# A change to a kernel

A Trainium2 kernel in Tile. Each change is traced through the code before it is run; then its result is given, and at the end why.

## The inputs

From the reference program:

~~~python
kernel_name = 'mk_recurrent_d1_jaxref_r2_9564ea'
_drawn_inputs = setup_inputs
def setup_inputs(seed: int=0):
    np.random.seed(seed)
    _w = jnp.asarray
    def _L0_attn_setup():
        import jax, jax.numpy as jnp
        import numpy as np
        D_MODEL = 1024
        N_HEADS = 16
        HEAD_DIM = D_MODEL // N_HEADS
        SCALE = HEAD_DIM ** (-0.5)
        key = jax.random.key(seed)
        ks = jax.random.split(key, 9)
        B, L, D = (4, 2048, D_MODEL)
        s = 1.0 / np.sqrt(D)
        inp = {'x': jax.random.normal(ks[0], (B, L, D), dtype=jnp.float32)}
        inp['Wq'] = jax.random.normal(ks[1], (D, D), dtype=jnp.float32) * s
        inp['bq'] = jnp.zeros((D,), dtype=jnp.float32)
        inp['Wk'] = jax.random.normal(ks[2], (D, D), dtype=jnp.float32) * s
        inp['bk'] = jnp.zeros((D,), dtype=jnp.float32)
        inp['Wv'] = jax.random.normal(ks[3], (D, D), dtype=jnp.float32) * s
        inp['bv'] = jnp.zeros((D,), dtype=jnp.float32)
        inp['Wo'] = jax.random.normal(ks[4], (D, D), dtype=jnp.float32) * s
        inp['bo'] = jnp.zeros((D,), dtype=jnp.float32)
        return inp
    _L0_attn_in = _L0_attn_setup()
    def _L0_ffn_setup():
        import jax, jax.numpy as jnp
        import numpy as np
        E = 8
        K = 2
        CAP = 256
        H = 1024
        F = 4096
        key = jax.random.key(seed)
        ks = jax.random.split(key, 6)
        inp = {'hidden_states': jax.random.normal(ks[0], (2, 512, H), jnp.float32), 'router_w': jax.random.normal(ks[1], (E, H), jnp.float32) * (0.01 / np.sqrt(H)), 'w1': jax.random.normal(ks[2], (F, H), jnp.float32) * (1.0 / np.sqrt(H)), 'b1': jax.random.normal(ks[3], (F,), jnp.float32) * 0.01, 'w2': jax.random.normal(ks[4], (H, F), jnp.float32) * (1.0 / np.sqrt(F)), 'b2': jax.random.normal(ks[5], (H,), jnp.float32) * 0.01}
        return inp
    _L0_ffn_in = _L0_ffn_setup()
    _d = {'L0_attn_x': _L0_attn_in['x'], 'L0_attn_Wq': _L0_attn_in['Wq'], 'L0_attn_bq': _L0_attn_in['bq'], 'L0_attn_Wk': _L0_attn_in['Wk'], 'L0_attn_bk': _L0_attn_in['bk'], 'L0_attn_Wv': _L0_attn_in['Wv'], 'L0_attn_bv': _L0_attn_in['bv'], 'L0_attn_Wo': _L0_attn_in['Wo'], 'L0_attn_bo': _L0_attn_in['bo'], 'L0_ffn_router_w': _L0_ffn_in['router_w'], 'L0_ffn_w1': _L0_ffn_in['w1'], 'L0_ffn_b1': _L0_ffn_in['b1'], 'L0_ffn_w2': _L0_ffn_in['w2'], 'L0_ffn_b2': _L0_ffn_in['b2']}
    _x0 = _d['L0_attn_x']
    _d['L0_attn_x'] = jax.random.normal(jax.random.fold_in(jax.random.key(seed), 1), (4, 1024, 1024), dtype=_x0.dtype)
    del _x0
    return _d
def setup_inputs(seed=0):
    import zlib
    import numpy as np
    out = dict(_drawn_inputs(seed))
    spreads = {'L0_attn_bq': (0.0, 0.432),
     'L0_attn_bk': (0.0, 0.333),
     'L0_attn_bv': (0.0, 0.1),
     'L0_attn_bo': (0.0, 2.0)}
    factors = {'L0_ffn_b1': 8.0, 'L0_ffn_b2': 8.0}
    for name, (base, spread) in spreads.items():
        noise = np.random.default_rng([zlib.crc32(name.encode()), seed]).standard_normal(out[name].shape)
        drawn = base * np.exp(spread * noise) if base else spread * noise
        out[name] = jnp.asarray(drawn.astype(out[name].dtype))
    for name, factor in factors.items():
        out[name] = (out[name] * factor).astype(out[name].dtype)
    return out
~~~

## The kernel

This version passes the check below. Parts that the changes do not touch are left out, as marked.

~~~python
from contextlib import ExitStack
import concourse.bass as bass
import concourse.tile as tile
from concourse import mybir
from concourse._compat import with_exitstack
from concourse.masks import make_identity, make_upper_triangular
F32 = mybir.dt.float32
F32R = mybir.dt.float32r
BF16 = mybir.dt.bfloat16
I32 = mybir.dt.int32
AF = mybir.ActivationFunctionType
ALU = mybir.AluOpType
AX = mybir.AxisListType
PSUM = bass.MemoryType.PSUM
DRAM = bass.MemoryType.DRAM
P = 128
NT = 4096
D = 1024
NF = 4096
NE = 8
CAP = 256
NSEL = NE * CAP
HEAD = NSEL + CAP
L = 1024
BT = 512
NJ = BT // P
DC = D // P
NQ = 4
SQ = 32
NA = P // SQ
FQ = D // NA
NB = BT // SQ
KC = 2
NK = DC // KC
NC = NT // P
EPS = 1e-5
NXIN = 4
TP = 2 * BT
NP = NSEL // TP
AHEAD = 3
# ... lines 41 to 57 left out
):
    nc = tc.nc
    cp = ctx.enter_context(tc.tile_pool(name="const", bufs=1))
    dp = ctx.enter_context(tc.tile_pool(name="dp", bufs=1, space=DRAM))
    big = ctx.enter_context(tc.tile_pool(name="big", bufs=2))
    early = ctx.enter_context(tc.tile_pool(name="early", bufs=1))
    ht = early.tile([P, 4, BT], F32, name="ht")
    first = ctx.enter_context(ExitStack())
    gone = ctx.enter_context(ExitStack())
    kp = first.enter_context(tc.tile_pool(name="kp", bufs=1))
    wp = first.enter_context(tc.tile_pool(name="wp", bufs=AHEAD))
    tp = first.enter_context(tc.tile_pool(name="tp", bufs=2))
    xp = gone.enter_context(tc.tile_pool(name="xp", bufs=2, side="right"))
    wrp = gone.enter_context(tc.tile_pool(name="wrp", bufs=AHEAD, side="right"))
    trp = first.enter_context(tc.tile_pool(name="trp", bufs=2, space=PSUM))
    mmp = first.enter_context(tc.tile_pool(name="mmp", bufs=4, space=PSUM))
    xnd = dp.tile([nt, D], F32, name="xnd")
    kvs = dp.tile([nt, D], F32, name="kvs")
    lst = dp.tile([nt, 2], I32, name="lst")
    xtd = [dp.tile([7 * 2 * P, 4 * BT], F32, name=f"xtd_{p}") for p in range(NP)]
    ident = kp.tile([P, P], F32, name="ident")
    make_identity(nc, ident)
    tri = kp.tile([P, P], BF16, name="tri")
    make_upper_triangular(nc, tri, val=1.0, diag=True)
    ones_b = kp.tile([P, P], BF16, name="ones_b")
    nc.gpsimd.memset(ones_b, 1.0)
    ones = kp.tile([P, BT], F32, name="ones")
    nc.gpsimd.memset(ones, 1.0)
    mhalf = kp.tile([P, 1], F32, name="mhalf")
    nc.gpsimd.memset(mhalf, -0.5)
    acol = cp.tile([P, 1], F32, name="acol")
    for a in range(NA):
        nc.gpsimd.memset(acol[a * SQ : (a + 1) * SQ], float(a))
    ssum = kp.tile([2 * NE, NE], F32, name="ssum")
# ... lines 92 to 94 left out
    x0 = big.tile([P, 2, NJ, D], F32, tag="xt", name="x0")
    for j in range(NJ):
        nc.sync.dma_start(x0[:, 0, j], x[j * P : (j + 1) * P, :])
    lg = kp.tile([P, NE, NC], F32, name="lg")
    carry = kp.tile([P, 6 * DC], F32, name="carry")[:, :DC]
    def load_piece(src, n):
        wr = wrp.tile([P, DC, P], F32, tag="wr", name=f"wr_{n}")
        nc.sync.dma_start(wr, src)
        return wr
    def split_piece(pool, wr, n):
        ws = pool.tile([P, 2, DC, P], F32R, tag="ws", name=f"ws_{n}")
        split((ws[:, 0], ws[:, 1]), wr)
        return ws
    class Stream:
        def __init__(self, pool, ahead, srcs, name):
            self.pool, self.ahead, self.srcs, self.name = pool, ahead, srcs, name
            self.loaded, self.split, self.used = [], [], 0
        def load(self, upto):
            while len(self.loaded) < min(upto, len(self.srcs)):
                n = f"{self.name}{len(self.loaded)}"
                self.loaded.append(load_piece(self.srcs[len(self.loaded)], n))
        def prepare(self, upto):
            while len(self.split) < min(upto, len(self.srcs)):
                j = len(self.split)
                self.load(j + 1)
                self.split.append(split_piece(self.pool, self.loaded[j], f"{self.name}{j}"))
        def next(self, ahead=None):
            i = self.used
            self.used += 1
            self.prepare(i + (ahead or self.ahead))
            self.load(i + 2 * self.ahead - 1)
            return self.split[i]
    def products(ps, ws, mv, c0=0, c1=BT):
        for k in range(DC):
            nc.tensor.matmul(ps, ws[:, 0, k], mv[:, 0, k, c0:c1], start=k == 0, stop=False)
            nc.tensor.matmul(ps, ws[:, 0, k], mv[:, 1, k, c0:c1], start=False, stop=False)
            nc.tensor.matmul(ps, ws[:, 1, k], mv[:, 0, k, c0:c1], start=False, stop=k == DC - 1)
    def split(dst, src):
        nc.scalar.copy(dst[0], src)
        nc.vector.tensor_tensor(dst[1], src, dst[0].bitcast(F32), ALU.subtract)
    def apart(ins, group):
        tc.declare_no_dep(ins.ins, group=group, reason="rows of their own")
        tc.add_to_no_dep_group(group, ins.ins)
    tasks = []
    def put(items, at=0, every=1):
        for i, stages in enumerate(items):
            for k, stage in enumerate(stages, at + i * every):
                while len(tasks) <= k:
                    tasks.append([])
                if stage:
                    tasks[k].append(stage)
    def step():
        if tasks:
            for t in tasks.pop(0):
                t()
    def finish():
        while tasks:
            step()
    def moments(xin, n):
        st = tp.tile([P, 2, 6], F32, tag="st", name=f"st_{n}")
        for h in range(2):
            nc.vector.bn_stats(st[:, h], xin[:, h * 512 : (h + 1) * 512])
        mv = tp.tile([P, 2], F32, tag="mv", bufs=3, name=f"mv_{n}")
        nc.vector.bn_aggr(mv, st)
        ve = tp.tile([P, 1], F32, tag="ve", bufs=3, name=f"ve_{n}")
        nc.vector.tensor_scalar(ve, mv[:, 1:2], EPS, None, ALU.add)
        r = tp.tile([P, 1], F32, tag="r", bufs=3, name=f"r_{n}")
        nc.gpsimd.tensor_tensor(r, ve, mhalf, ALU.pow)
        return mv, ve, r
    def normed(xin, mv, ve, r, n, xn=None):
        t = tp.tile([P, 1], F32, tag="nt", name=f"nt_{n}")
        nc.vector.scalar_tensor_tensor(t, r, r, ve, ALU.mult, ALU.mult)
        nc.vector.tensor_scalar(t, t, -0.5, 1.5, ALU.mult, ALU.add)
        nc.vector.tensor_tensor(r, r, t, ALU.mult)
        if xn is None:
            xn = xp.tile([P, D], F32, tag="xn", name=f"xn_{n}")
        nc.vector.tensor_scalar(xn, xin, mv[:, 0:1], r, ALU.subtract, ALU.mult)
        return xn
    def by_quarter(rows_ap, r0, n, c0=0, w=FQ):
        return [
            rows_ap[r0 : r0 + n * SQ, a * FQ + c0 : a * FQ + c0 + w].rearrange(
                "(b j) f -> j b f", j=SQ
            )
            for a in range(NA)
        ]
    def part_of(t, a):
        return t[a * SQ : (a + 1) * SQ]
    in_order = [False]
    def in_turn(ins):
        if not in_order[0]:
            tc.keep_in_program_order(ins)
    def turned(dst, g):
        t = nc.vector.transpose(
            dst.rearrange("p c (b j) -> p b c j", j=SQ),
            g.rearrange("p (b c i) -> p b c i", b=NA, i=SQ),
        )
        in_turn(t)
    def columns(xt, c0, c1):
        w = xt.shape[-1]
        return slice(c0 % w, c0 % w + c1 - c0)
    def into_xt(xt, j, pt):
        cols = columns(xt, j * P, (j + 1) * P)
        split((xt[:, 0, :, cols], xt[:, 1, :, cols]), pt)
    def turn_rows(xt, j, g, n):
        pt = trp.tile([P, DC, P], F32, tag="tr", name=f"pt_{n}")
        turned(pt, g)
        into_xt(xt, j, pt)
    def by_chunk(t, order):
        return t.rearrange(f"p ({order} i) -> p a c i", a=NA, c=DC)
    def first_items(xt):
        def item(j):
            t = {}
            xj, nj = x0[:, 0, j], x0[:, 1, j]
            def stats():
                t["m"] = moments(xj, f"0_{j}")
            def turn():
                pt = trp.tile([P, DC, P], F32, tag="tr", name=f"pt_0_{j}")
                for c in range(DC):
                    nc.tensor.transpose(pt[:, c], nj[:, c * P : (c + 1) * P], ident)
                into_xt(xt, j, pt)
            def norm():
                normed(by_chunk(xj, "a c"), *t["m"], f"0_{j}", by_chunk(nj, "c a"))
            return stats, norm, turn
        return [item(j) for j in range(NJ)]
    def prep_item(xt, b, j, store):
# ... lines 220 to 222 left out
        def rows_in():
            t["x"] = xp.tile([P, D], F32, tag="xin", bufs=NXIN, name=f"xin_{n}")
            nc.sync.dma_start(t["x"], x[r0 : r0 + P, :])
        def stats():
            if store:
                nc.sync.dma_start(out[r0 : r0 + P, :], t["x"])
            t["m"] = moments(t["x"], n)
        def norm():
            t["n"] = normed(t["x"], *t["m"], n)
        def norm_out():
            nc.sync.dma_start(xnd[r0 : r0 + P, :], t["n"])
        def norm_in():
            g = xp.tile([P, D], F32, tag="xin", bufs=NXIN, name=f"xg_{n}")
            for a, src in enumerate(by_quarter(xnd, r0, NA)):
                nc.sync.dma_start(part_of(g, a).rearrange("p (b f) -> p b f", b=NA), src)
            t["g"] = g
# ... lines 239 to 242 left out
    def router(xt, b, j0, j1):
        w = (j1 - j0) * P
        cols = columns(xt, j0 * P, j1 * P)
        pl = mmp.tile([P, BT], F32, tag="mm", name=f"pl_{b}_{j0}")[:, :w]
# ... lines 247 to 252 left out
        lt = tp.tile([2 * NE, BT], F32, tag="t512", bufs=5, name=f"lt_{b}_{j0}")
        nc.scalar.copy(lt[:, :w], pl[: 2 * NE])
        def total():
            pr = mmp.tile([P, NJ, NE], F32, tag="mm", name=f"pr_{b}_{j0}")
            for j in range(j1 - j0):
                nc.tensor.matmul(pr[:, j], lt[:, j * P : (j + 1) * P], ssum, start=True, stop=True)
            nc.vector.tensor_copy(
                lg[:, :, b * NJ + j0 : b * NJ + j1],
                pr[:, : j1 - j0].rearrange("p j e -> p e j"),
            )
        return total
    def router_item(xt, b, j0=0, j1=NJ):
        t = {}
        def logits():
            t["total"] = router(xt, b, j0, j1)
        return [logits, lambda: t["total"]()]
    def put_block(xt, b, at, j0=0, j1=NJ, store=True):
        for j, k in zip(range(j0, j1), at):
            put([prep_item(xt, b, j, store)], k)
        put([router_item(xt, b, j0, j1)], at[j1 - j0 - 1] + 8)
    def elu1(ps, bcol, n, w):
        kb = tp.tile([P, BT], F32, tag="t512", bufs=5, name=f"kb_{n}")[:, :w]
        nc.scalar.activation(kb, ps, AF.Identity, bias=bcol)
        ex = tp.tile([P, BT], F32, tag="t512", bufs=5, name=f"ex_{n}")[:, :w]
        nc.vector.tensor_scalar(ex, kb, 0.0, None, ALU.min)
        nc.scalar.activation(ex, ex, AF.Exp)
        step()
        nc.vector.scalar_tensor_tensor(kb, kb, 1.0, ex, ALU.add, ALU.max)
        return kb
    stores = []
    def store_sums(**queue):
        while stores:
            stores.pop(0)(**queue)
    class Part:
        def __init__(self, xt, b, c0=0, c1=BT):
            self.xt, self.b, self.c0, self.c1 = xt, b, c0, c1
            self.w, self.r0 = c1 - c0, b * BT + c0
            self.x0 = columns(xt, c0, c1).start
            self.nb = self.w // SQ
        def chunk(self, e):
            self.n = f"{self.b}_{self.c0}_{e}"
            self.ps = [
                mmp.tile([P, BT], F32, tag="mm", name=f"p{a}_{self.n}")[:, : self.w]
                for a in "kv"
            ]
        def products(self, i, ws, c0=0, c1=None):
            c1 = self.w if c1 is None else c1
            products(self.ps[i][:, c0:c1], ws, self.xt, self.x0 + c0, self.x0 + c1)
        def keys(self, e):
            self.ph = elu1(self.ps[0], bk[:, e : e + 1], self.n, self.w)
        def sums(self, e, end=False):
# ... lines 304 to 307 left out
            ks = tp.tile([P, BT], F32, tag="t512", bufs=5, name=f"ks_{self.n}")[:, :w]
# ... lines 309 to 314 left out
            if c == 0:
                tag, bufs, nb = ("ke", 1, self.nb) if end else ("kr", 2, NB)
                self.rows = kq.tile(
# ... lines 318 to 322 left out
            if c == DC // 2 - 1:
                def store(t=self.rows[:, : self.nb], queue=nc.scalar):
                    for a, dst in enumerate(by_quarter(kvs, r0, self.nb, h * FQ // 2, FQ // 2)):
                        queue.dma_start(dst, part_of(t, a).rearrange("p b c i -> p b (c i)"))
# ... lines 327 to 357 left out
    def routing(rp, ncol):
        def t3(name, dt=F32):
            return rp.tile([P, NE, ncol], dt, name=f"{name}_{ncol}")
        def t2(name, dt=F32):
            return rp.tile([P, ncol], dt, name=f"{name}_{ncol}")
        def over_e(a):
            return a.rearrange("p e c -> p c e")
        def wide(a):
            return a.unsqueeze(1).to_broadcast([P, NE, ncol])
# ... lines 367 to 372 left out
        oh = rp.tile([P, NE, 2, ncol], BF16, name=f"oh_{ncol}")
        ohf = oh.rearrange("p e k c -> p (e k c)")
        keep_on = rp.tile([P, NE, 2 * ncol], F32, name=f"keep_on_{ncol}")
        rank = t3("rank")
        work = rp.tile([P, NE, 2, ncol], F32, name=f"work_{ncol}")
        row = rp.tile([P, ncol, 2], I32, name=f"row_{ncol}")
        slot = t2("slot", I32)
        def constants():
            nc.gpsimd.iota(
                rank, pattern=[[-1, NE], [0, ncol]], base=NE, channel_multiplier=0,
                allow_small_or_imprecise_dtypes=True,
            )
            nc.gpsimd.iota(tid_i, pattern=[[P, ncol]], base=0, channel_multiplier=1)
            nc.gpsimd.tensor_copy(tid, tid_i)
            nc.gpsimd.memset(keep_on, 1.0)
            nc.gpsimd.memset(keep_on[:, :, 0:1], 0.0)
# ... lines 389 to 409 left out
        def places():
            pp = mmp.tile([P, 512], F32, tag="mm", name=f"pp_{ncol}")[:, :w]
            nc.tensor.matmul(pp, tri, ohf, start=True, stop=True)
            pa = mmp.tile([P, 512], F32, tag="mm", name=f"pa_{ncol}")[:, :w]
            nc.tensor.matmul(pa, ones_b, ohf, start=True, stop=True)
            cnt = rp.tile([P, NE], F32, name=f"cnt_{ncol}")
# ... lines 416 to 419 left out
            inc = rp.tile([P, w], F32, name=f"inc_{ncol}")
# ... lines 421 to 435 left out
        def slots():
            p2 = mmp.tile([P, 2, ncol], F32, tag="mm", name=f"p2_{ncol}")
# ... lines 438 to 449 left out
        def scatters():
            for c in range(ncol):
                apart(
                    nc.gpsimd.indirect_dma_start(
                        out=lst,
                        out_offset=bass.IndirectOffsetOnAxis(ap=slot[:, c : c + 1], axis=0),
                        in_=row[:, c],
                        in_offset=None,
                    ),
                    f"lst{ncol}",
                )
        return [constants, best, places, slots, scatters]
    def new_xt(n):
        return big.tile([P, 2, DC, BT], F32R, tag="xt", name=f"xt_{n}")
    class Slots:
        def __init__(self, s):
            self.s = s
            self.it = cp.tile([P, NJ, 2], I32, name=f"it_{s}")
            self.half = cp.tile([P, 2, NJ], I32, name=f"half_{s}")
            self.raw = cp.tile([P, NB, 1], I32, name=f"raw_{s}")
            self.at = cp.tile([P, NB, 1], I32, name=f"at_{s}")
            self.eighth = cp.tile([P, 2, NB], I32, name=f"eighth_{s}")
        def places(self):
            rows_ap = lst[self.s * BT : (self.s + 1) * BT, :]
            for a in range(NA):
                in_turn(
                    nc.gpsimd.dma_start(
                        part_of(self.raw, a),
                        rows_ap[:, 0:1].rearrange("(b j) w -> j b w", j=SQ),
                    )
                )
            in_turn(
                nc.gpsimd.tensor_scalar(self.at, self.raw, float(NA), acol, ALU.mult, ALU.add)
            )
        def load(self):
            rows_ap = lst[self.s * BT : (self.s + 1) * BT, :]
            in_turn(nc.gpsimd.dma_start(self.it, rows_ap.rearrange("(j p) w -> p j w", p=P)))
            for h in range(2):
                nc.gpsimd.tensor_scalar(
                    self.eighth[:, h], self.at[:, :, 0], 2.0, float(h), ALU.mult, ALU.add
                )
                nc.gpsimd.tensor_scalar(
                    self.half[:, h], self.it[:, :, 0], 2.0, float(h), ALU.mult, ALU.add
                )
        def weight(self, j):
            return self.it.bitcast(F32)[:, j, 1:2]
        def quarters(self, g, src, j):
            for b in range(NA):
                gather(
                    g[:, b * FQ : (b + 1) * FQ],
                    src.rearrange("n (a f) -> (n a) f", a=NA),
                    self.at[:, j * NA + b],
                )
        def eighths(self, g, src, h, j):
            for b in range(NA):
                gather(
                    g[:, b * P : (b + 1) * P],
                    src.rearrange("n (a h f) -> (n a h) f", a=NA, h=2),
                    self.eighth[:, h, j * NA + b : j * NA + b + 1],
                )
    def gather(dst, src, idx):
        in_turn(
            nc.gpsimd.indirect_dma_start(
                out=dst,
                out_offset=None,
                in_=src,
                in_offset=bass.IndirectOffsetOnAxis(ap=idx, axis=0),
            )
        )
# ... lines 519 to 521 left out
            def fetch():
                for i in range(2):
                    g[i] = buf(f"g{p}_{j}_{i}")
                    slots[2 * p + i].quarters(g[i], xnd, j)
            def turn():
                for i in range(2):
                    r = buf(f"x{p}_{j}_{i}")
                    turned(r.rearrange("p (c t) -> p c t", c=DC), g[i])
                    v[0, i], v[1, i] = r[:, :BT], r[:, BT:]
            def out_of(i, src):
                o = buf(f"o{p}_{j}_{i}")
                oh = o.bitcast(F32R).rearrange("p (u h k t) -> h p u k t", u=2, h=2, k=2)
                split((oh[0], oh[1]), src.rearrange("p (u k t) -> p u k t", u=2, k=2))
                dst = xtd[p].rearrange("(i u p) (s t) -> i u p s t", i=7, u=2, s=4)[i - 1]
                for u, ou in enumerate(o.rearrange("p (u s t) -> u p s t", u=2, s=4)):
                    nc.gpsimd.dma_start(dst[u, :, :, j * P : (j + 1) * P], ou)
            def plain():
                out_of(1, v[0, 0])
                out_of(2, v[1, 0])
            def sums():
                t = buf(f"t{p}_{j}")
                v["t1"], v["t2"] = t[:, :BT], t[:, BT:]
                nc.vector.tensor_tensor(v["t1"], v[0, 1], v[0, 0], ALU.subtract)
                nc.vector.tensor_tensor(v["t2"], v[1, 1], v["t1"], ALU.subtract)
                out_of(6, v["t2"])
            def sums2():
                nc.vector.tensor_tensor(v[0, 1], v[1, 1], v[0, 1], ALU.subtract)
                nc.vector.tensor_tensor(v[1, 0], v[1, 0], v["t2"], ALU.subtract)
                out_of(7, v[0, 1])
                out_of(5, v["t1"])
            def rest():
                out_of(4, v[1, 0])
                out_of(3, v[1, 1])
            return fetch, turn, plain, sums, sums2, rest
        return [item(j) for j in range(NJ)]
    def kv_srcs(blocks):
        return [w[e] for _ in range(blocks) for e in range(DC) for w in (wk, wv)]
# ... lines 559 to 561 left out
    stream = Stream(wp, AHEAD, srcs, "w")
    stream.load(2)
    bs = cp.tile([P, 3 * DC + NF // P], F32, name="bs")
    nc.sync.dma_start(bs, bias)
    bq, bk, bv = (bs[:, i * DC : (i + 1) * DC] for i in range(3))
    b1 = bs[:, 3 * DC :]
    rw_raw = kp.tile([P, DC, NE], F32, name="rw_raw")
    nc.sync.dma_start(rw_raw, rw)
    rws = kp.tile([P, DC, 2 * NE], F32R, name="rws")
    def store_x0():
        for j in range(NJ):
            nc.sync.dma_start(out[j * P : (j + 1) * P, :], x0[:, 0, j])
    def store_n0(j):
        xn = xp.tile([P, D], F32, tag="xn", name=f"n0_{j}")
        nc.vector.tensor_copy(by_chunk(xn, "a c"), by_chunk(x0[:, 1, j], "c a"))
        nc.sync.dma_start(xnd[j * P : (j + 1) * P, :], xn)
    order = {mybir.EngineType.PE, mybir.EngineType.DVE, mybir.EngineType.Activation}
    kq = first.enter_context(tc.tile_pool(name="kq", bufs=2))
    slots = [Slots(s) for s in range(NSEL // BT)]
    def chosen_items():
        def item(i, j):
            g = xp.tile([P, D], F32, tag="xin", bufs=NXIN, name=f"gx_{i}_{j}")
            def turn():
                turned(
                    work[:, 2 * i : 2 * i + 2, :, j * P : (j + 1) * P].rearrange(
                        "p h c t -> p (h c) t"
                    ),
                    g,
                )
            slots[i].quarters(g, xnd, j)
            return turn
        return [lambda i=i, j=j: item(i, j) for i in range(2) for j in range(NJ)]
    def chosen_sums():
        nc.vector.tensor_tensor(work[:, 2], work[:, 3], work[:, 2], ALU.subtract)
        nc.vector.tensor_tensor(ht, work[:, 2], work[:, 0], ALU.add)
    def left_quarter(dst, src, i, j):
        nc.sync.dma_start(
            dst.rearrange("p m (k f) -> p m k f", k=4),
            src[4 * i : 4 * i + 4, :, 4 * j : 4 * j + 4].rearrange("m p k f -> p m k f"),
        )
    later = {}
    uid = [0]
    def name(n):
        uid[0] += 1
        return f"{n}_{uid[0]}"
    class Unit:
        def __init__(self, side, i):
            pool = later["fu" if (i + 1) % 3 < 2 else "fp"]
            self.t = pool.tile(
                [P, 2, 2 * BT], F32R, tag=f"{side}{(i + 1) % 3}", name=name(side)
            )
        def cast(self, src):
            self.src = src
            shape = dict(a=src.shape[1])
            self.parts = [self.t[:, h].rearrange("p (a f) -> p a f", **shape) for h in range(2)]
            nc.scalar.copy(self.parts[0], src)
        def low(self):
            nc.vector.tensor_tensor(
                self.parts[1], self.src, self.parts[0].bitcast(F32), ALU.subtract
            )
    def by_chunks(t):
        return [t[:, 2 * u : 2 * u + 2] for u in range(2)]
    def by_blocks(t):
        return [t[:, :, u * 2 * P : (u + 1) * 2 * P] for u in range(2)]
    raw = [early.tile([P, 4, BT], F32, name=f"raw_{i}") for i in range(2)]
    begun = {"a": [], "b": []}
    def room_for_units():
        gone.close()
        later["fu"] = ctx.enter_context(
            tc.tile_pool(name="fu", bufs=1, side="right", reuse_waits="tile")
        )
    def first_units():
        for side, parts in (("a", by_blocks(raw[0])), ("b", by_chunks(work[:, 0]))):
            for u in range(2):
                begun[side].append(Unit(side, 2 + u))
                begun[side][u].cast(parts[u])
        for u in range(2):
            for side in "ab":
                begun[side][u].low()
    with tc.manual_schedule(engines=order), tc.tile_pool(name="rp", bufs=1) as rp:
        xt = new_xt("0")
# ... lines 643 to 649 left out
        def router_weights():
            split((rws[:, :, 0:NE], rws[:, :, NE : 2 * NE]), rw_raw)
        xh = None
        for b in range(nhead):
# ... lines 654 to 658 left out
            if b < nhead - 1:
                nxt = new_xt(f"{b + 1}")
                put_block(nxt, b + 1, (0, 1, 2, 4) if b == nhead - 2 else (0, 2, 4, 6))
            if b == nhead - 3 and chead:
                xh = kp.tile([P, 2, DC, BT // 2], F32R, name="xh")
# ... lines 664 to 670 left out
            if b == nhead - 1:
# ... lines 672 to 679 left out
                work = big.tile([P, 4, NK, BT], F32, tag="xt", name="work")
# ... lines 681 to 683 left out
                for at in (16, 18, 19, 20, 22, 23, 25, 26):
                    put([[lambda: turns.pop(0)()]], at=at // half)
                put([[chosen_sums]], at=27 // half)
                put([[sl.places] for sl in slots[2:]], at=28 // half)
                put([[sl.load] for sl in slots], at=28 // half)
                put([[lambda i=i: left_quarter(raw[i], w1, i, 0)] for i in range(2)])
            kv_block(parts, stream, list(turn[2:]) if b == 0 else [], b == nhead - 1)
            if b < nhead - 1:
                xt = nxt
        finish()
    store_sums(queue=nc.gpsimd)
    first.close()
    sp = ctx.enter_context(tc.tile_pool(name="sp", bufs=9, reuse_waits="tile"))
    sp.tile([P, 2 * P], F32, tag="room", bufs=1, name="room")
    fp = ctx.enter_context(tc.tile_pool(name="fp", bufs=1, reuse_waits="tile"))
    later["fp"] = fp
    fps = ctx.enter_context(tc.tile_pool(name="fps", bufs=2, space=PSUM, reuse_waits="tile"))
    bq1, nbq = (cp.tile([P, DC], F32, name=n) for n in ("bq1", "nbq"))
    nc.gpsimd.tensor_scalar(bq1, bq, 1.0, None, ALU.add)
    nc.gpsimd.tensor_scalar(nbq, bq, -1.0, None, ALU.mult)
    PHASES = ("load", "pre", "cast0", "evac", "low0", "add", "cast1", "low1", "post", "raw")
    hooks = {}
    plan = []
    def on(n, phase, f):
        hooks.setdefault((n, phase), []).append(f)
    def quarter(n, pool=fp):
        return pool.tile([P, 4, BT], F32, name=n)
    raw += [quarter(f"raw_{i}") for i in range(2, 5)]
    hid = big.tile([P, 4, NK, BT], F32, tag="xt", name="hid")
    hq = {(i, j): hid[:, 2 * i + j] for i in range(2) for j in range(2)}
    hq["t"] = ht
    yq = {(i, j): work[:, 2 * i + j] for i in range(2) for j in range(2)}
    yq[0] = quarter("y0")
    def small(n):
        return sp.tile([P, D], F32, tag="s4", name=name(n))
    def sub(dst, a, b):
        nc.vector.tensor_tensor(dst, a, b, ALU.subtract)
    def plus(dst, a, b):
        nc.vector.tensor_tensor(dst, a, b, ALU.add)
    def whole(t):
        return t.rearrange("p a f -> p (a f)")
    def of_chunks(t):
        v = t.rearrange("p h (k f) -> p h k f", k=2)
        return lambda h, k, m: v[:, h, k, m * P : (m + 1) * P]
    def of_blocks(t):
        v = t.rearrange("p h (m k f) -> p h m k f", m=4, k=2)
        return lambda h, k, m: v[:, h, m, k]
    def all_chunks(t):
        v = t.rearrange("p h (k f) -> p h k f", k=2)
        return lambda h, k: v[:, h, k]
    def built(n, side, src, halves, view):
        units = plan_at(n)[side]
        plan_at(n)[side + "view"] = view
        if n == 1:
            units.update(enumerate(begun[side]))
            return
        for u in range(2):
            def cast(u=u):
                x = Unit(side, 2 * n + u)
                x.cast(halves(src())[u])
                units[u] = x
            on(n - 1, f"cast{u}", cast)
            on(n - 1, f"low{u}", lambda u=u: units[u].low())
    def fetched(n, p, i):
        units = plan_at(n)["b"]
        def load():
            src = tokens(p, i)
            for u in range(2):
                x = units[u] = Unit("b", 2 * n + u)
                nc.sync.dma_start(flat(x), src[u])
        on(n - 1, "load", load)
        plan_at(n)["bview"] = all_chunks
    def tokens(p, i):
        return xtd[p].rearrange("(i u p) f -> i u p f", i=7, u=2)[i - 1]
    def flat(x):
        return x.t.bitcast(F32).rearrange("p h f -> p (h f)")
    def plan_at(n):
        while len(plan) < n:
            plan.append({"a": {}, "b": {}})
        return plan[n - 1]
    def multiply(n):
        s = plan_at(n)
        if s["first"]:
            s["ps"][0] = fps.tile([P, 4, BT], F32, tag="ps", bufs=2, name=name("ps"))
        ps = s["ps"][0]
# ... lines 769 to 771 left out
        for u, m in order_of:
            a, b = s["aview"](s["a"][u].t), s["bview"](s["b"][u].t)
            for k in range(2):
                for i, (h, l) in enumerate(((0, 0), (0, 1), (1, 0))):
                    nc.tensor.matmul(
                        ps[:, m],
# ... lines 778 to 783 left out
    ROWS = (1, 6, 2, 7, 5, 4, 3)
    COLS = (1, 2, 6, 5, 7, 3, 4)
    def chains(n0, order, groups):
        where = {i: [None] for g in groups for i in g[:1]}
        for g in groups:
            for i in g:
                k = order.index(i)
                plan_at(n0 + 1 + k).update(first=i == g[0], ps=where[g[0]])
    def left_weights(n0, src, view=None):
        q = dict(zip(((0, 0), (1, 0), (1, 1), "t", (0, 1)), raw))
        raw[:] = (q[k] for k in ((0, 0), "t", (1, 0), (1, 1), (0, 1)))
        def load(*keys):
            for key in keys:
                left_quarter(q[key], src, *key)
        if n0:
            on(n0 - 4, "raw", lambda: load((0, 0)))
            on(n0 - 3, "raw", lambda: load((1, 0)))
        on(max(n0 - 2, -1), "raw", lambda: load((1, 1)))
        on(n0 - 1, "raw", lambda: load((0, 1)))
        on(n0, "add", lambda: sub(q["t"], q[0, 0], q[1, 0]))
        on(n0 + 1, "pre", lambda: plus(q[1, 0], q[1, 0], q[1, 1]))
        on(n0 + 1, "pre", lambda: sub(q[0, 0], q[1, 0], q[0, 0]))
        on(n0 + 3, "add", lambda: sub(q[0, 1], q[0, 1], q[0, 0]))
        for k, key in enumerate(((0, 0), (0, 0), (0, 1), "t", (1, 0), (1, 1), (0, 1))):
            built(n0 + 1 + k, "a", lambda key=key: q[key], by_blocks, of_blocks)
    def right_weights(n0, src, ahead=0):
        q = dict(zip(((0, 0), (0, 1), (1, 1), "t", (1, 0)), raw))
        raw[:] = (q[k] for k in ("t", (0, 1), (0, 0), (1, 1), (1, 0)))
        def load(*keys):
            for i, j in keys:
                nc.sync.dma_start(
                    q[i, j].rearrange("p (a k) f -> p a (k f)", a=2),
                    src[j, 2 * i : 2 * i + 2].rearrange("a p k f -> p a (k f)"),
                )
        on(n0 - 4, "raw", lambda: load((0, 0), (0, 1)))
        on(n0 - 3, "raw", lambda: load((1, 1)))
        on(n0 - 1, "raw", lambda: load((1, 0)))
        def t1():
            sub(q["t"], q[0, 1], q[0, 0])
            sub(q[0, 1], q[1, 1], q[0, 1])
        on(n0 - 1 - ahead, "post" if ahead else "add", t1)
        on(n0, "post", lambda: sub(q[0, 0], q[1, 1], q["t"]))
        on(n0 + 5, "add", lambda: sub(q[1, 0], q[1, 0], q[0, 0]))
        for k, key in enumerate(((0, 0), (1, 0), (0, 0), "t", (0, 1), (1, 1), (1, 0))):
            built(n0 + 1 + k, "b", lambda key=key: q[key], by_chunks, all_chunks)
    def left_tokens(n0, h):
        on(n0 + 1, "post", lambda: plus(h["t"], h[0, 1], h[1, 1]))
        on(n0 + 2, "pre", lambda: sub(h[0, 1], h[0, 0], h[0, 1]))
        on(n0 + 2, "pre", lambda: sub(h[0, 0], h["t"], h[0, 0]))
        on(n0 + 4, "add", lambda: sub(h[1, 0], h[1, 0], h[0, 0]))
        for k, key in enumerate(((0, 0), (1, 0), (0, 0), "t", (0, 1), (1, 0), (1, 1))):
            built(n0 + 1 + k, "a", lambda key=key: h[key], by_chunks, of_chunks)
    def right_tokens(n0, p):
        if n0:
            for k, i in enumerate(ROWS):
                fetched(n0 + 1 + k, p, i)
            return
        x = {(i, j): work[:, 2 * j + i] for i in range(2) for j in range(2)}
        t2 = hq["t"]
        on(1, "add", lambda: sub(x[0, 0], x[1, 1], t2))
        on(3, "add", lambda: sub(x[1, 0], x[1, 0], t2))
        keys = {1: (0, 0), 2: (1, 0), 3: (1, 1), 4: (1, 0), 5: (0, 0), 7: (0, 1)}
        for k, i in enumerate(ROWS):
            built(1 + k, "b", lambda i=i: t2 if i == 6 else x[keys[i]], by_chunks, all_chunks)
            def keep(k=k, i=i):
                for u in range(2):
                    nc.sync.dma_start(tokens(p, i)[u], flat(plan_at(1 + k)["b"][u]))
            on(k + 1, "raw", keep)
    def features(n0, p, src, act, then=None):
        h = dict(hq)
        left_weights(n0, src)
        right_tokens(n0, p)
        chains(n0, ROWS, ((1, 2), (6, 7, 4), (5, 3)))
        ps = {k: plan_at(n0 + k)["ps"] for k in range(1, 8)}
        def e1():
            nc.scalar.copy(whole(h[1, 0]), whole(ps[1][0]))
        def more(k, key, base):
            plus(h[key], ps[k][0], h[base])
        def c11():
            act(h[0, 0], ps[3][0], 0, 0)
        def last(k, key, base):
            more(k, key, base)
            act(h[key], h[key], *key)
        if then:
            for k, key, src in (
                (4, (0, 0), ps[3]), (6, (1, 1), None), (7, (1, 0), None), (8, (0, 1), None)
            ):
                on(
                    n0 + k, "add" if src else "post",
                    lambda key=key, src=src: then(h[key], src[0] if src else h[key], *key),
                )
        on(n0 + 2, "evac", e1)
        on(n0 + 3, "evac", lambda: more(2, (0, 1), (1, 0)))
        on(n0 + 4, "evac", c11)
        on(n0 + 5, "evac", lambda: more(4, (1, 1), (1, 0)))
        on(n0 + 6, "evac", lambda: last(5, (1, 1), (1, 1)))
        on(n0 + 7, "evac", lambda: last(6, (1, 0), (1, 0)))
        on(n0 + 8, "evac", lambda: last(7, (0, 1), (0, 1)))
        return h
    def over_blocks(row):
        return row.unsqueeze(1).to_broadcast([P, 4, BT])
    def hidden(n0, p, s):
        def act(dst, src, i, j):
            for m in range(4):
                fc = s * DC + i * 4 + m
                nc.scalar.activation(dst[:, m], src[:, m], AF.Gelu, bias=b1[:, fc : fc + 1])
        return features(n0, p, w1[s * DC : (s + 1) * DC], act)
    def outputs(n0, h, src, ahead=0):
        left_tokens(n0, h)
        right_weights(n0, src, ahead)
        chains(n0, COLS, ((1,), (2,), (6, 7, 4), (5, 3)))
        return {k: plan_at(n0 + k)["ps"] for k in range(1, 8)}
    def ffn_out(n0, h, s, y):
        ps = outputs(n0, h, w2[s])
        new = list(yq) if s == 0 else []
        def first(k, key, j):
            new.remove(key)
            if j is None:
                nc.scalar.copy(whole(y[key]), whole(ps[k][0]))
            else:
                plus(y[key], ps[k][0], over_blocks(y["b"][:, j * BT : (j + 1) * BT]))
        def add(k, key, j):
            if key in new:
                first(k, key, j)
            else:
                plus(y[key], ps[k][0], y[key])
        if s == 0:
            def row():
                y["b"] = small("b2")
                nc.gpsimd.dma_start(y["b"], rows[0:1, :].broadcast_to([P, D]))
            on(n0, "load", row)
        for k, key, j in (
            (1, 0, None), (2, (0, 0), 0), (3, (0, 1), 1), (4, (1, 1), 1), (5, (1, 1), 1),
            (6, (0, 1), 1), (7, (1, 0), 0),
        ):
            on(n0 + k + 1, "evac", lambda k=k, key=key, j=j: add(k, key, j))
    def queries(n0, p):
        kvt = {}
        def fetch(i, j):
            g = kvt["g", i, j] = [small("gk") for _ in range(2)]
            for jj in range(4):
                slots[2 * p + j].eighths(
                    g[jj // 2][:, jj % 2 * BT : (jj % 2 + 1) * BT], kvs, i, jj
                )
        def turn(i, j):
            t = kvt[i, j] = []
            for half in range(2):
                t.append(small("kv"))
                for jj in range(2):
                    turned(
                        t[half].rearrange("p (c f) -> p c f", c=4)[:, :, jj * P : (jj + 1) * P],
                        kvt["g", i, j][half][:, jj * BT : (jj + 1) * BT],
                    )
        def act(dst, src, i, j):
            if dst is src:
                r = [small("ex") for _ in range(2)]
                r = [r[m // 2][:, m % 2 * BT : (m % 2 + 1) * BT] for m in range(4)]
            else:
                r = [dst[:, m] for m in range(4)]
            kvt["r", i, j] = r
            for m in range(4):
                e = 4 * i + m
                nc.scalar.activation(r[m], src[:, m], AF.Relu, bias=nbq[:, e : e + 1], scale=-1.0)
                nc.scalar.activation(r[m], r[m], AF.Exp, scale=-1.0)
        def then(dst, src, i, j):
            for m in range(4):
                e = 4 * i + m
                nc.vector.scalar_tensor_tensor(
                    dst[:, m], src[:, m], bq1[:, e : e + 1], kvt["r", i, j][m], ALU.add, ALU.max
                )
            for half in range(2):
                c = dst[:, :, half * 2 * P : (half + 1) * 2 * P]
                nc.vector.scalar_tensor_tensor(
                    c, c, (D // 16) ** -0.5,
                    kvt[i, j][half].rearrange("p (c f) -> p c f", c=4), ALU.mult, ALU.mult,
                )
        h = features(n0, p, wq, act, then)
        for k, d, key in (
            (-14, 2, (0, 0)), (-12, 2, (1, 1)), (-6, 3, (1, 0)), (1, 2, (0, 1))
        ):
            on(n0 + k, "load", lambda key=key: fetch(*key))
            on(n0 + k + d, "post", lambda key=key: turn(*key))
        return h
    def finals(n0, y, p):
        def total(key):
            plus(y[key], y[key], y[0])
        for k, key in ((2, (0, 0)), (2, (1, 1)), (2, (0, 1)), (4, (1, 0))):
            on(n0 + k, "add", lambda key=key: total(key))
        def silu(key):
            for m in range(4):
                nc.scalar.activation(
                    y[key][:, m], y[key][:, m], AF.Silu, scale=slots[2 * p + key[0]].weight(m)
                )
        for k, key in ((2, (0, 0)), (2, (1, 1)), (3, (0, 1)), (3, (1, 0))):
            on(n0 + 7 + k, "post", lambda key=key: silu(key))
    def result(n0, h, y, p):
        ps = outputs(n0, h, wo[0], 1)
        c = {}
        def row():
            c["b"] = small("bo")
            nc.gpsimd.dma_start(c["b"], rows[1:2, :].broadcast_to([P, D]))
        on(n0, "load", row)
        def pair(t):
            return [x.rearrange("p (m f) -> p m f", m=2) for x in t]
        def e1():
            c[1] = pair([small("e1") for _ in range(2)])
            for half in range(2):
                src = ps[1][0][:, 2 * half : 2 * half + 2]
                plus(c[1][half], src, c["b"][:, BT:].unsqueeze(1).to_broadcast([P, 2, BT]))
            c[0] = y[0]
            plus(c[0], ps[1][0], over_blocks(c["b"][:, :BT]))
        def done(key, parts):
            i, j = key
            for m in range(4):
                src = parts(m)
                apart(
                    nc.gpsimd.indirect_dma_start(
                        out=out.rearrange("n (a f) -> (n a) f", a=2),
                        out_offset=bass.IndirectOffsetOnAxis(
                            ap=slots[2 * p + i].half[:, j, m : m + 1], axis=0
                        ),
                        in_=src,
                        in_offset=None,
                        compute_op=ALU.add,
                    ),
                    "out",
                )
        def c11():
            t = pair([small("c11") for _ in range(2)])
            for half in range(2):
                v = slice(2 * half, 2 * half + 2)
                plus(t[half], ps[2][0][:, v], c[0][:, v])
                nc.vector.tensor_tensor(t[half], t[half], y[0, 0][:, v], ALU.mult)
            done((0, 0), lambda m: t[m // 2][:, m % 2])
        def more(k, key):
            c[key] = h["t" if key == (0, 1) else (0, 1)]
            for half in range(2):
                v = slice(2 * half, 2 * half + 2)
                plus(c[key][:, v], ps[k][0][:, v], c[1][half])
        def last(k, key, base):
            rows_of = range(4) if n0 + k == len(plan) else [slice(0, 4)]
            for v in rows_of:
                plus(c[base][:, v], ps[k][0][:, v], c[base][:, v])
                nc.vector.tensor_tensor(c[base][:, v], c[base][:, v], y[key][:, v], ALU.mult)
            done(key, lambda m: c[base][:, m])
# ... lines 1029 to 1035 left out
    n0 = 0
# ... lines 1037 to 1063 left out
def kernel_body(ctx: ExitStack, tc: tile.TileContext, *args: bass.AP):
    nc = tc.nc
    ip = ctx.enter_context(tc.tile_pool(name="ip", bufs=1))
    leasti = ip.tile([P, 1], I32, name="leasti")
    tile_first_tokens(tc, *args, leasti, HEAD)
    least = nc.values_load(leasti[0:1, 0:1], min_val=0, max_val=NT)
    with tc.If(least < CAP):
        tile_first_tokens(tc, *args, leasti, NT)
_INS = ["x", "wq", "wk", "wv", "w1", "w2", "wo", "rw", "bias", "rows"]
def _laid_out(**a):
    import numpy as np
    def pieces(w):
        o = w.shape[0]
        w = w.reshape(o // P, P, NA, DC, SQ).transpose(0, 2, 4, 3, 1)
        return np.ascontiguousarray(w).reshape(o // P, P, DC, P)
    def columns(b):
        return b.reshape(-1, P).T
    def row_pieces(w):
        o, i = w.shape
        w = w.T.reshape(i // D, NK, KC, P, 2, D // 2)
        return np.ascontiguousarray(w.transpose(0, 4, 1, 3, 2, 5)).reshape(
            i // D, 2, NK, P, DC, P
        )
# ... lines 1087 to 1105 left out
def kernel(**inputs):
# ... lines 1107 to 1111 left out
    args = [
        nc.dram_tensor(
# ... lines 1114 to 1117 left out
    out = nc.dram_tensor("out_0", (NT, D), F32, kind="ExternalOutput").ap()
# ... lines 1119 to 1123 left out
~~~

## The check

Each version is built for the chip and then run in the instruction-level simulator with its race detector on. The run must end, and the outputs must be finite and agree with the reference within bounds. A version can fail by a data race, a semaphore race, a deadlock, NaN or inf, wrong values, a read of memory that it has not written, or a refusal by the build. The simulator fills memory that was never written with NaN and refuses most reads of bytes that still belong to an earlier tile. Tile gives a tile its slot at its first write; tiles of one tag take their slots in the order in which the code first writes them, while other ready work may be reordered; a deadlock over slots is found when the kernel is built.

## Change 1, to the kernel above

~~~diff
--- before.py
+++ after.py
@@ -594,10 +594,11 @@
     def chosen_sums():
         nc.vector.tensor_tensor(work[:, 2], work[:, 3], work[:, 2], ALU.subtract)
         nc.vector.tensor_tensor(ht, work[:, 2], work[:, 0], ALU.add)
-    def left_quarter(dst, src, i, j):
-        nc.sync.dma_start(
+    def left_quarter(dst, src, i, j, queue=nc.sync, **how):
+        queue.dma_start(
             dst.rearrange("p m (k f) -> p m k f", k=4),
             src[4 * i : 4 * i + 4, :, 4 * j : 4 * j + 4].rearrange("m p k f -> p m k f"),
+            **how,
         )
     later = {}
     uid = [0]
@@ -606,10 +607,12 @@
         return f"{n}_{uid[0]}"
     class Unit:
         def __init__(self, side, i):
-            pool = later["fu" if (i + 1) % 3 < 2 else "fp"]
-            self.t = pool.tile(
-                [P, 2, 2 * BT], F32R, tag=f"{side}{(i + 1) % 3}", name=name(side)
-            )
+            place = (i + 1) % 3
+            tag = f"{side}{place}"
+            self.t = later.pop(tag, None)
+            if self.t is None:
+                pool = later["fu" if place < 2 else "fp"]
+                self.t = pool.tile([P, 2, 2 * BT], F32R, tag=tag, name=name(side))
         def cast(self, src):
             self.src = src
             shape = dict(a=src.shape[1])
@@ -693,10 +696,14 @@
         finish()
     store_sums(queue=nc.gpsimd)
     first.close()
-    sp = ctx.enter_context(tc.tile_pool(name="sp", bufs=9, reuse_waits="tile"))
-    sp.tile([P, 2 * P], F32, tag="room", bufs=1, name="room")
     fp = ctx.enter_context(tc.tile_pool(name="fp", bufs=1, reuse_waits="tile"))
     later["fp"] = fp
+    fp.tile([P, 2 * P], F32, name="room")
+    brow = fp.tile([P, D], F32, name="brow")
+    later.update(
+        (f"{side}2", fp.tile([P, 2, 2 * BT], F32R, tag=f"{side}2", name=f"{side}2"))
+        for side in "ab"
+    )
     fps = ctx.enter_context(tc.tile_pool(name="fps", bufs=2, space=PSUM, reuse_waits="tile"))
     bq1, nbq = (cp.tile([P, DC], F32, name=n) for n in ("bq1", "nbq"))
     nc.gpsimd.tensor_scalar(bq1, bq, 1.0, None, ALU.add)
@@ -708,12 +715,15 @@
         hooks.setdefault((n, phase), []).append(f)
     def quarter(n, pool=fp):
         return pool.tile([P, 4, BT], F32, name=n)
-    raw += [quarter(f"raw_{i}") for i in range(2, 5)]
+    y0 = quarter("y0")
+    last_raw = quarter("raw_4")
+    raw += [quarter(f"raw_{i}") for i in range(2, 4)] + [last_raw]
+    sp = ctx.enter_context(tc.tile_pool(name="sp", bufs=8, reuse_waits="tile"))
     hid = big.tile([P, 4, NK, BT], F32, tag="xt", name="hid")
     hq = {(i, j): hid[:, 2 * i + j] for i in range(2) for j in range(2)}
     hq["t"] = ht
     yq = {(i, j): work[:, 2 * i + j] for i in range(2) for j in range(2)}
-    yq[0] = quarter("y0")
+    yq[0] = y0
     def small(n):
         return sp.tile([P, D], F32, tag="s4", name=name(n))
     def sub(dst, a, b):
@@ -791,20 +801,24 @@
                 plan_at(n0 + 1 + k).update(first=i == g[0], ps=where[g[0]])
     def left_weights(n0, src, view=None):
         q = dict(zip(((0, 0), (1, 0), (1, 1), "t", (0, 1)), raw))
-        raw[:] = (q[k] for k in ((0, 0), "t", (1, 0), (1, 1), (0, 1)))
+        raw[:] = (q[k] for k in ((0, 0), (1, 0), "t", (1, 1), (0, 1)))
         def load(*keys):
             for key in keys:
                 left_quarter(q[key], src, *key)
         if n0:
             on(n0 - 4, "raw", lambda: load((0, 0)))
             on(n0 - 3, "raw", lambda: load((1, 0)))
-        on(max(n0 - 2, -1), "raw", lambda: load((1, 1)))
+        on(n0 - 2, "raw", lambda: left_quarter(q["t"], src, 1, 0))
+        on(
+            n0 - 1, "load",
+            lambda: left_quarter(q["t"], src, 1, 1, nc.gpsimd, accum_op=ALU.add),
+        )
         on(n0 - 1, "raw", lambda: load((0, 1)))
-        on(n0, "add", lambda: sub(q["t"], q[0, 0], q[1, 0]))
-        on(n0 + 1, "pre", lambda: plus(q[1, 0], q[1, 0], q[1, 1]))
-        on(n0 + 1, "pre", lambda: sub(q[0, 0], q[1, 0], q[0, 0]))
+        on(n0, "raw", lambda: load((1, 1)))
+        on(n0, "add", lambda: sub(q[1, 0], q[0, 0], q[1, 0]))
+        on(n0 + 1, "pre", lambda: sub(q[0, 0], q["t"], q[0, 0]))
         on(n0 + 3, "add", lambda: sub(q[0, 1], q[0, 1], q[0, 0]))
-        for k, key in enumerate(((0, 0), (0, 0), (0, 1), "t", (1, 0), (1, 1), (0, 1))):
+        for k, key in enumerate(((0, 0), (0, 0), (0, 1), (1, 0), "t", (1, 1), (0, 1))):
             built(n0 + 1 + k, "a", lambda key=key: q[key], by_blocks, of_blocks)
     def right_weights(n0, src, ahead=0):
         q = dict(zip(((0, 0), (0, 1), (1, 1), "t", (1, 0)), raw))
@@ -909,7 +923,7 @@
                 plus(y[key], ps[k][0], y[key])
         if s == 0:
             def row():
-                y["b"] = small("b2")
+                y["b"] = brow
                 nc.gpsimd.dma_start(y["b"], rows[0:1, :].broadcast_to([P, D]))
             on(n0, "load", row)
         for k, key, j in (
@@ -980,7 +994,7 @@
         ps = outputs(n0, h, wo[0], 1)
         c = {}
         def row():
-            c["b"] = small("bo")
+            c["b"] = brow
             nc.gpsimd.dma_start(c["b"], rows[1:2, :].broadcast_to([P, D]))
         on(n0, "load", row)
         def pair(t):
~~~

### Trace

1. The hunks, in order.
 - `left_quarter` gains `queue` and `**how`.
 - `Unit.__init__` takes a ready tile through `later.pop(tag, None)`.
 - After `first.close()`, `fp` opens first and makes `room`, `brow`, `a2`, `b2`. `y0` and `raw_2..4` follow, and then `sp` opens with `bufs=8` where it had 9.
 - `yq[0] = y0`.
 - `left_weights` loads quarter (1,0) into `q["t"]` as well, accumulates (1,1) onto it from gpsimd, loads `q[1, 1]` later, swaps the roles of `t` and (1,0), and schedules one hook at `n0 - 2` without `max`.
 - `ffn_out` and `result` use `brow` in place of a `small` tile.

2. Does `later.pop` hand out a tile wrongly? Begun units have i = 2, 3, so places 0 and 1 in `fu`. At n=2, i = 4 gives place 2 (popped `a2`) and i = 5 gives place 0. At n=3, i = 6, 7 give places 1 and 2; the key is gone, so `pool.tile` makes a new tile of tag `a2` in `fp`. Tags and shapes agree, and each unit is written by `cast` or `load` before `multiply` reads it. Closed.

3. Is the accumulating DMA legal? The Trainium skill's DMA page allows accumulation during a DMA only from GpSimd, and `nc.gpsimd` is passed. Both sides are F32. The same page warns that nothing holds the bytes between the accumulate's read and write. Here the earlier sync load and the accumulate name the same tile `q["t"]`, so Tile puts a semaphore wait between them, provided that the load is emitted first.

4. Algebra of `left_weights`. Old: t = w00 − w10, then q10 = w10 + w11, then q00 = q10 − w00. New: q10 = w00 − w10, qt = w10 + w11, q00 = qt − w00. The `built` list swaps "t" and (1,0) to match: entry 3 reads the difference, entry 4 the sum. `sub(q[0,1], q[0,1], q[0,0])` at n0+3 is the same. Values agree.

5. Are the buffers free at the new load times? Call the entries r0..r4; after the left stage the new order is r0, r1, r3, r2, r4.
 - The next right stage starts at nR = n0+7. It loads r0 and r1 at n0+3 "raw": r0 is last read at n0+3 "add", r1 is cast at n0+3. Both come earlier.
 - It loads r3 at n0+4 "raw"; the sum is cast and subtracted at n0+4, earlier.
 - Its `t` is r2, written at nR−1 "add" = n0+6, or n0+5 "post" with `ahead`; r2's reads are in the cast and low phases of n0+5. Free.
 - From right to the next left at nL = nR+7, left `t` is the right (1,1). The new load is at nL−2 = nR+5 "raw"; entry 5 casts it at nR+5 and subtracts it by "low1". Free.
 - Left (1,1) is the right (0,0), now written at nL "raw", later than before, and first cast at nL+5.
 No stale value.

6. Is `q["t"]` written before the accumulate in the first stage, n0 = 0? The load is hooked at (−2, "raw") and the accumulate at (−1, "load"). The old line was `max(n0 - 2, -1)`, which moved n0 = 0 to −1, suggesting a driver that begins at −1. If so, the base load never runs and the accumulate reads unwritten bytes of `raw_3`. The driver lies in lines 1037 to 1063, which are left out, so this stays possible only.

7. Does `brow` lose a row still needed? For `ffn_out` with s = 0 the row is written at its n0 "load" and read through n0+8 "evac". `result` writes the row at its own n0 and reads it in `e1`. That stage needs the finished y and h, so the uses are stages apart. As a single tile, its write-after-read is tracked. Closed.

8. Space: `brow` adds 128 × 1024 F32, 4 KiB a partition, and `sp` drops one 4 KiB slot. The other tiles only move. Net growth is nil.

9. Are 8 slots of tag `s4` enough? Live tiles around `queries` at n0 = N:
 - N−14: `fetch(0,0)` takes 2 `gk`.
 - N−12 "load": `fetch(1,1)` takes 2 more; "post": `turn(0,0)` takes 2 `kv`, peak 6, and the first 2 `gk` go free.
 - N−10: `turn(1,1)` takes 2 `kv`; 4 `kv` stay.
 - N−6 and N−3: `fetch(1,0)` and `turn(1,0)` leave 6 `kv` live.
 - N+1 "load": `fetch(0,1)` takes 2 `gk`. Now 8 are live.
 - N+3 "post": `turn(0,1)` does `t.append(small("kv"))` and transposes into it from `gk[0]`. That needs a ninth slot.
 When is a slot released? `kv[0,0]` is last read by `then` for (0,0), hooked at N+4 "add". `kv[1,1]` goes at N+6, `kv[1,0]` at N+7. `gk[0]` goes free only after the transposes into the new `kv` tile.

10. Did 9 slots suffice? With 9, the first `kv` takes the ninth; its two transposes release `gk[0]`, which the second `kv` takes. At N+4 `kv[0,0]` goes. So 9 is the exact peak. Neither `b2` (early stages) nor `bo` (allocated when `result` starts, around N+7) was among those nine, so moving them to `brow` does not lower that peak.

11. Can DVE run `then` for (0,0) ahead of the blocked transpose? Both are VectorE instructions, and `then` comes later in the code. `turned` calls `in_turn`, which keeps program order unless `in_order[0]` is set; `order` lists DVE among the manually scheduled engines. If DVE follows code order here, the transpose waits for a slot that only a later DVE instruction can release: a cycle. Free reordering would avoid it, but whether this section runs under `manual_schedule` lies in the left-out lines. The hand-placed phases point to code order.

12. Checking later peaks: at N+6 there are 6 `kv` plus 2 `ex`, 8; at N+7, 4 `kv` plus 2 `ex`, 6. `e1` and `c11` come after that. The overflow is only at N+3, and it recurs for each p.

13. Weighing. The slot count of step 9 is arithmetic on printed lines: nine tiles are needed and eight are present, with the release later on the same engine. A build that looks for slot cycles meets this before any simulation. The possible missing base load of step 6 would leave a read of unwritten memory. The forecast is a deadlock over the slots of `sp`, with the unwritten read as second candidate.

Verdict before the run: it deadlocks (chance of passing: 24 in 100).

### Result

The version deadlocked.

~~~text
DeadlockException: Deadlock detected!
Tile kv_331_8248 (needed by I-8249, InstStreamTranspose from kernel.py::187) is waiting for a slot of tag 's4' of pool 'sp' (bufs=8); all of that tag's slots are held by gk_318_8067, gk_319_8068, kv_254_7184, kv_255_7187, kv_264_7314, kv_265_7317, kv_301_7820, kv_302_7823.
Tile ps_337_8330 (needed by I-8331, InstMatmult from kernel.py::786) is waiting for a slot of tag 'ps' of pool 'fps' (bufs=2); all of that tag's slots are held by ps_315_8014, ps_322_8125.
Tile a_341_8387 (needed by I-8388, InstTensorCopy from kernel.py::620) is waiting for a slot of tag 'a0' of pool 'fu' (bufs=1); all of that tag's slots are held by a_335_8308.
If the tiles on a line above must be live at the same time, raise bufs= for their tag or give some of them another tag.
  line 1133, in kernel: with tile.TileContext(nc) as tc:
~~~

## Trying a fix

Step 9 found it: kv_331 of turn(0,1) needs a ninth s4 slot; six kv and gk_318, gk_319 hold bufs=8. Turning after N+4 "add" frees kv_254, kv_255 without more space. Step 6's load at -2 likely never runs, so it is mended too.

~~~diff
--- before.py
+++ after.py
@@ -809,7 +809,7 @@
             on(n0 - 4, "raw", lambda: load((0, 0)))
             on(n0 - 3, "raw", lambda: load((1, 0)))
-        on(n0 - 2, "raw", lambda: left_quarter(q["t"], src, 1, 0))
+        on(max(n0 - 2, -1), "raw", lambda: left_quarter(q["t"], src, 1, 0))
         on(
-            n0 - 1, "load",
+            n0 - 1, "load" if n0 else "raw",
             lambda: left_quarter(q["t"], src, 1, 1, nc.gpsimd, accum_op=ALU.add),
         )
@@ -974,5 +974,5 @@
         h = features(n0, p, wq, act, then)
         for k, d, key in (
-            (-14, 2, (0, 0)), (-12, 2, (1, 1)), (-6, 3, (1, 0)), (1, 2, (0, 1))
+            (-14, 2, (0, 0)), (-12, 2, (1, 1)), (-6, 3, (1, 0)), (1, 3, (0, 1))
         ):
             on(n0 + k, "load", lambda key=key: fetch(*key))
~~~

At N+4 "post" four kv and two gk are live, so the two new kv make eight. At N+6 six kv and two ex make eight again; the row is used only at N+9. The first stage now loads and then accumulates at (-1, "raw"), where the old load stood. No tile grows. The remaining risk is an allocation in the left-out lines, or a fault that the deadlock hid. Chance of passing: 85 in 100.

The patched version passed the check.

The run confirms that the (0,1) turn at N+4 "post" fits eight slots and cures the fault for the check; the patched version was not run on a chip. It keeps the change but holds the (0,1) `gk` pair a stage longer. The two changed lines of `left_weights`, a guess at the left-out driver, were not tested alone, so nothing proves the load at −2 a fault. That the row is used only at N+9 rests on left-out lines, among them those that hook `e1`; the row lies in `brow` and takes no slot of `s4`.

## Why change 1 failed

Rule: a tile takes its slot at its first write, and when all slots of its tag are held, the write waits for a release. If every release lies behind that write, the build stops. The check and its message state this. Before the change the ninth slot protected these lines: it took the first `kv`, whose two transposes released `gk[0]` for the second.

On a chip. The build stops while the instructions are being ordered, so no program exists and nothing reaches a chip.

The trace in hindsight. The forecast was right. Step 9 decided it: the nearest release lies behind the write that waits.

Step 11's question whether the vector order is free to change is settled in effect: the build did not escape the wait. Step 6's doubt about the hook at `n0 - 2` was not the fault that stopped the build. The patched version moves that load and the accumulate together with the turn, so its run does not show whether the hook alone would have failed.

Steps 6 and 11 rested on left-out lines, as did step 12's remark that `e1` and `c11` come later and step 10's placing of `b2` and `bo`.

To carry over. When a change lowers a tag's `bufs`, adds a tile of that tag or lets one live longer, count the tiles of that tag live at each hook in the planned schedule. Where all slots are held, check whether the next tile's first write must precede every instruction that would release a slot.
